# A change to a kernel

A Trainium2 kernel in raw Bass. Each change is traced through the code before it is run; then its result is given, and at the end why.

## The inputs

From the reference program:

~~~python
kernel_name = 'mk_adj_preln_d1_adj_r2_1c3452'
~~~

The reference program's inputs, by name, type and shape:

~~~text
x: float32 [2048, 256]
adj: int32 [2048, 2048]
nodemask: int32 [2048]
L0_gnn_h_target: float32 [2048, 256]
L0_gnn_ln1_scale: float32 [256]
L0_gnn_ln1_bias: float32 [256]
L0_gnn_Wq: float32 [256, 256]
L0_gnn_bq: float32 [256]
L0_gnn_Wk: float32 [256, 256]
L0_gnn_bk: float32 [256]
L0_gnn_Wv: float32 [256, 256]
L0_gnn_bv: float32 [256]
L0_gnn_Wo: float32 [256, 256]
L0_gnn_bo: float32 [256]
L0_gnn_ln2_scale: float32 [256]
L0_gnn_ln2_bias: float32 [256]
L0_gnn_W1: float32 [256, 1024]
L0_gnn_W2: float32 [1024, 256]
~~~

## The kernel

This version passes the check below. Parts that the changes do not touch are left out, as marked.

~~~python
from contextlib import ExitStack
import concourse.bass as bass
from concourse import mybir
F32 = mybir.dt.float32
F32R = mybir.dt.float32r
BF16 = mybir.dt.bfloat16
I32 = mybir.dt.int32
U16 = mybir.dt.uint16
ACT = mybir.ActivationFunctionType
ALU = mybir.AluOpType
AX_X = mybir.AxisListType.X
P = 128
HEADS = 8
HD = 32
# ... lines 15 to 19 left out
CHUNK = 512
TILES = CHUNK // P
RING = 12
# ... lines 23 to 27 left out
def graph_attention(nc, x, adj, nodemask, h_target, ln1_scale, ln1_bias, Wq, bq, Wk, bk, Wv, bv, Wo, bo,
                    ln2_scale, ln2_bias, W1, W2, out):
    S, D = x.shape
    FF = W1.shape[1]
    NCH = S // CHUNK
    ST = S // P
    DC = D // P
    FC = FF // P
    GROUPS = D // P
    PER = P // HD
    PAIRS = PER // 2
    GT = GROUPS * ST
# ... lines 40 to 48 stand in the diff
        c, g, i = place(k)
        return (c * GROUPS + g) * OPS + max(ADDED.index(i) - 1, 0) * PAIRS + pair + 1
    x_rows = x.rearrange("(n p) d -> p n d", p=P)
    ht_rows = h_target.rearrange("(n p) d -> p n d", p=P)
# ... lines 53 to 61 left out
    ht_saved = nc.dram_tensor("ht_saved", [P, ST, D], F32).ap()
    PACK = CHUNK * HEADS // P
    with ExitStack() as ctx:
        def sb(name, shape, dt, scope=ctx):
            return scope.enter_context(nc.sbuf_tensor(name, shape, dt))
        def sem(name):
            return ctx.enter_context(nc.semaphore(name))
        slot = [ctx.enter_context(nc.psum_tensor(f"slot{i}", [P, 2, CHUNK], F32)) for i in range(SLOTS)]
        acc = ctx.enter_context(nc.psum_tensor("acc", [P, 2, CHUNK], F32))
        slot4 = [s[:].rearrange("p a (b c) -> p (a b) c", c=D) for s in slot]
        acc4 = acc[:].rearrange("p a (b c) -> p (a b) c", c=D)
        VECTORS = (ln1_scale, ln1_bias, bk, bq, ln2_scale, ln2_bias, bv)
        NV = DC * len(VECTORS) + ST
        ident = sb("ident", [P, P], F32)
        ones = sb("ones", [P, HD], F32)
        vec_rows = sb("vec_rows", [NV, P], F32)
        columns = sb("columns", [P, NV], F32)
        gamma1, beta1, kbias, qbias_raw, gamma2_col, beta2_col, bv_col = (
            columns[:, DC * n:DC * n + DC] for n in range(len(VECTORS)))
        nodes = sb("nodes", [P, ST], F32)
        qbias = sb("qbias", [P, GROUPS], F32)
        warm = sb("warm", [P, 1], F32)
# ... lines 84 to 104 left out
        htn = sb("htn", [P, ST, D], F32)
        with ExitStack() as late:
            w1_lo = sb("w1_lo", [P, DC, FF], F32R, late)
# ... lines 108 to 120 left out
        with ExitStack() as late:
            w1_hi = sb("w1_hi", [P, DC, FF], F32R, late)
            w2_hi = sb("w2_hi", [P, FC, D], F32R, late)
# ... lines 124 to 163 left out
        probs = sb("probs", [P, RING, 2, CHUNK], F32, att)
        added_up = sb("added_up", [P, PAIRS, 2, CHUNK], F32, att)
        sums_wide = sb("sums_wide", [P, CHUNK], F32, att)
        raw = maskT[:, (LAST - 1) % 2].rearrange("p i t -> p (i t)").bitcast(F32)
        w1_raw = raw[:, 0:DC * FF].rearrange("p (c n) -> p c n", c=DC)
        w2_raw = raw[:, DC * FF:DC * FF + FC * D].rearrange("p (f d) -> p f d", f=FC)
        first = maskT[:, 1].rearrange("p i t -> p (i t)").bitcast(F32)
        bv_wide = first[:, 0:DC * P].rearrange("p (c n) -> p c n", c=DC)
        bo_row = first[:, DC * P:DC * P + D]
        x_in = [sem(f"x_in{c}") for c in range(NCH)]
        x_in_half = [sem(f"x_in_half{h}") for h in range(HALF)]
        ht_in = [sem(f"ht_in{c}") for c in range(NCH)]
# ... lines 176 to 203 left out
        q_projected = sem("q_projected")
        k_hi_out = sem("k_hi_out")
        k_lo_out = sem("k_lo_out")
        v_out = sem("v_out")
# ... lines 208 to 213 stand in the diff
        wo_in = sem("wo_in")
        rows_in = sem("rows_in")
        bv_spread = sem("bv_spread")
        rest_projected = sem("rest_projected")
        rest_made = sem("rest_made")
        adj_in = [sem("adj_in_even"), sem("adj_in_odd")]
        mask_turned = [sem("mask_turned_even"), sem("mask_turned_odd")]
# ... lines 221 to 227 stand in the diff
        context_out = sem("context_out")
        sums_out = sem("sums_out")
        sums_stored = sem("sums_stored")
        sums_in = sem("sums_in")
# ... lines 232 to 240 left out
        w1_hi_made = sem("w1_hi_made")
        w1_lo_made = sem("w1_lo_made")
        w2_hi_made = sem("w2_hi_made")
# ... lines 244 to 258 left out
        warmed = sem("warmed")
# ... lines 260 to 286 left out
        gate = {n: sem(f"gate_{n}") for n in ("sp", "pool", "act", "dve", "pe")}
        block = ctx.enter_context(nc.Block())
        def rows_of(c):
            return slice(c * TILES, (c + 1) * TILES)
        def half_of(h):
            return slice(h * TILES // HALF, (h + 1) * TILES // HALF)
        def cols_of(c):
# ... lines 294 to 299 stand in the diff
            return v.rearrange("(o d) -> o d", o=1).to_broadcast([P, D])
        def load_flag(engine, name):
            engine.wait_ge(flag_made, 2)
            engine.sem_inc(gate[name], 1)
# ... lines 304 to 309 left out
        def source_steps(c):
            return SECOND * (c - 1) + HALF * HALF_STEPS if c else 0
        TARGET_A = 2 * TILES + 1
# ... lines 313 to 318 stand in the diff
        def _(sp):
            def turn_mask(c, t):
                n = c * TILES + t
# ... lines 322 to 330 left out
            def store_sums(c, g):
                G = c * GROUPS + g
                sp.wait_ge(sums_out, G + 1)
                sp.dma_start(sums_saved[g * PER:(g + 1) * PER, cols_of(c)], sums_wide[0:P:HD, :]
# ... lines 335 to 338 left out
            def spread_inverse(c):
# ... lines 340 to 344 left out
                for g in range(GROUPS):
                    heads = inverse_saved[g * PER:(g + 1) * PER, cols_of(c)]
                    sp.dma_start(inverse[:, g, :], heads[:, None, :].to_broadcast([PER, HD, CHUNK])
# ... lines 348 to 352 left out
            def load_queries(c):
                sp.wait_ge(scored, GT * (c - 1))
                sp.wait_ge(q_kept, 32 * NCH)
# ... lines 356 to 364 left out
            sp.dma_start(htn[:, rows_of(0), :], ht_rows[:, rows_of(0), :]).then_inc(ht_in[0], 16)
# ... lines 366 to 370 left out
            for c in range(1, NCH):
                sp.dma_start(htn[:, rows_of(c), :], ht_rows[:, rows_of(c), :]).then_inc(ht_in[c], 16)
# ... lines 373 to 376 left out
            sp.dma_start(ht_saved, htn[:]).then_inc(ht_kept, 16)
# ... lines 378 to 381 left out
            sp.wait_ge(k_lo_out, GROUPS * NCH)
            sp.dma_start(k_hi_saved, k_hi[:].bitcast(F32)).then_inc(kept, 16)
            sp.dma_start(k_lo_saved, k_lo[:].bitcast(F32)).then_inc(kept, 16)
            for c in range(NCH):
# ... lines 386 to 394 left out
                    load_queries(c + 1)
                if c == LAST:
                    sp.wait_ge(masked, UC * c)
# ... lines 398 to 403 stand in the diff
                if c == 0:
# ... lines 405 to 411 stand in the diff
            def store_last(ts, ds, results):
                sp.wait_ge(summed, TILES * LAST + results)
                sp.dma_start(out_rows[:, rows_of(LAST), ds][:, ts, :], result[:, ts, ds]).then_inc(stored, 16)
            for c in range(LAST):
                for half in range(2):
                    ts = slice(half * TILES // 2, (half + 1) * TILES // 2)
                    sp.wait_ge(summed, TILES * c + (half + 1) * TILES // 2)
                    sp.dma_start(out_rows[:, rows_of(c), :][:, ts, :], result[:, ts, :]).then_inc(stored, 16)
                sp.dma_start(xr[:], x_rows[:, rows_of(c + 1), :]).then_inc(x_again, 16)
                if c == LAST - 1:
                    sp.wait_ge(ht_kept, 16)
                    sp.wait_ge(q_kept, 32 * NCH)
                    general = load_flag(sp, "sp")
            store_last(slice(0, TILES), slice(0, P), TILES)
            for half in range(2):
                store_last(slice(half * TILES // 2, (half + 1) * TILES // 2), slice(P, D),
                           TILES + (half + 1) * TILES // 2)
            sp.wait_ge(stored, 32 * LAST + 48)
            with sp.If(general):
# ... lines 431 to 438 left out
                with sp.Fori(0, ST) as j:
                    sp.wait_ge(slow_scored, j * HEADS + 1)
                    sp.sem_inc(gate["sp"], 1)
                    sp.wait_ge(slow_summed, j + 1)
                    sp.sem_inc(gate["sp"], 1)
# ... lines 444 to 447 left out
                    sp.dma_start(slow_y[:], ht_saved[:, bass.ds(j, 1), :].rearrange("p o d -> p (o d)")
                                 ).then_inc(slow_x_in, 16)
                    sp.wait_ge(slow_summed, j + 2)
                    sp.sem_inc(gate["sp"], 1)
# ... lines 452 to 455 left out
        def _(pool):
# ... lines 457 to 462 left out
            nc.gpsimd.memset(ones[:], 1.0).then_inc(made, 1)
# ... lines 464 to 475 left out
            load_adj(1, 0)
            load_adj(1, 1)
            def add_up(c, g, i, pair):
# ... lines 479 to 492 stand in the diff
                cc = context[:, g, cols_of(c)]
                nc.gpsimd.tensor_tensor(cc, cc, inverse[:, g, :], ALU.mult).then_inc(divided, 1)
            wide = [P, TILES, D]
            def make_residual(c, step):
                h = htn[:, rows_of(c), :]
                if step == 0:
# ... lines 499 to 504 stand in the diff
                    pool.wait_ge(residual, 2 * c + 1)
                    nc.gpsimd.tensor_tensor(h, h, rest_row[:, None, :].to_broadcast(wide), ALU.add
                                            ).then_inc(residual, 1)
            for c in range(NCH):
                for g in range(GROUPS):
                    for i in ADDED[1:]:
                        for pair in range(PAIRS):
                            add_up(c, g, i, pair)
                        n = c + 1 + g
                        if i in (ADDED[4], ADDED[6]) and n < NCH and (c or g):
# ... lines 515 to 530 stand in the diff
            general = load_flag(pool, "pool")
            with pool.If(general):
                pool.wait_ge(slow_loaded, 16 * 7)
                with pool.Fori(0, ST) as j:
                    pool.wait_ge(slow_masked, j * (PAIRS * HEADS) + 1)
# ... lines 536 to 539 left out
        def _(act):
# ... lines 541 to 543 left out
            def rectify(ts):
                for t in ts:
# ... lines 546 to 553 left out
            def root_of(ts):
                nc.scalar.activation(rstd[:, ts, :], spread[:, ts, :], ACT.Sqrt).then_inc(rooted_h, 1)
# ... lines 556 to 565 left out
            def normalise(ts):
                for t in ts:
# ... lines 568 to 585 left out
            def values_out(c):
                act.wait_ge(v_projected, c + 1)
                nc.scalar.copy(V[:, rows_of(c), :], slot4[2]).then_inc(v_out, 1)
# ... lines 589 to 610 left out
            nc.scalar.activation(warm[:], ones[:, 0:1], ACT.Sqrt).then_inc(warmed, 1)
# ... lines 612 to 664 left out
            def exponentials(u):
                act.wait_ge(masked, u + 1)
                p = probs[:, u % RING]
                nc.scalar.activation(p, p, ACT.Exp).then_inc(exped, 1)
            def evacuate_context(G):
                c, g = G // GROUPS, G % GROUPS
                act.wait_ge(context_done, G + 1)
                if G == 0:
                    act.wait_ge(q_kept, 32 * NCH)
                nc.scalar.copy(context[:, g, cols_of(c)], acc[:, 0, :]).then_inc(context_out, 1)
            def evacuate_sums(G):
                act.wait_ge(closed, G + 1)
                if G:
                    act.wait_ge(sums_stored, 16 * G)
                nc.scalar.activation(sums_wide[:], acc[:, 1, :], ACT.Copy, bias=FLOOR).then_inc(sums_out, 1)
            def split_weights(step):
                if step == 0:
# ... lines 682 to 700 stand in the diff
                if c == 0:
                    act.wait_ge(w1_lo_made, 1)
                    act.wait_ge(kept, 16 * 3)
                if c >= 2:
# ... lines 705 to 709 left out
            def gelu(c):
                if c:
                    act.wait_ge(narrowed, DC * c)
                for f in range(FC):
                    n = c * FC + f
                    act.wait_ge(widened, n + 1)
                    if n >= 2:
                        act.wait_ge(gelu_lo, n - 1)
# ... lines 718 to 724 stand in the diff
                if c < LAST:
                    y_affine(c + 1)
            general = load_flag(act, "act")
            with act.If(general):
# ... lines 729 to 732 left out
                with act.Fori(0, ST) as j:
                    for h in range(HEADS):
# ... lines 735 to 737 left out
                        for b in range(2):
                            nc.scalar.copy(turned[:, b * (ST // 2):(b + 1) * (ST // 2), :],
                                           slot[b][:].rearrange("p a (i t) -> p (a i) t", t=P)
                                           ).then_inc(slow_copied, 1)
                        if h % PER == PER - 1:
                            act.wait_ge(slow_done, j * HEADS + h + 1)
                            nc.scalar.copy(slow_context[:, h // PER, :], acc[:, 0, 0:P]).then_inc(slow_out, 1)
                    act.wait_ge(slow_y_turned, j + 1)
                    nc.scalar.copy(slow_yT[:].rearrange("p d t -> p (d t)"), slot[2][:, 1, 0:DC * P]
                                   ).then_inc(slow_y_out, 1)
                    act.wait_ge(slow_widened, j + 1)
                    for b in range(2):
                        nc.scalar.activation(slow_hidden[:, b * (FC // 2):(b + 1) * (FC // 2), :],
                                             slot[0][:, b, :].rearrange("p (f t) -> p f t", t=P),
                                             ACT.Gelu_apprx_tanh).then_inc(slow_gelu, 1)
        @block.vector
        def _(dve):
            def row_stats(src, t0, into, into0, signal, done, tiles=TILES):
                for t in range(tiles):
                    nc.vector.bn_stats(stats[:, t, :], src[:, t0 + t, :]).then_inc(signal, 1)
                dve.wait_ge(signal, done + tiles)
                for t in range(tiles):
                    nc.vector.bn_aggr(into[:, into0 + t, :], stats[:, t, :]).then_inc(signal, 1)
                dve.wait_ge(signal, done + 2 * tiles)
            def inverse_root(w, r, signal, done, tiles=TILES):
                step = newton[:, 0:tiles, :]
                nc.vector.reciprocal(r, r).then_inc(signal, 1)
                dve.wait_ge(signal, done + 1)
                nc.vector.tensor_tensor(step, r, r, ALU.mult).then_inc(signal, 1)
# ... lines 767 to 783 left out
            def variances(ts, into0, base, tiles):
                dve.wait_ge(rectified, ts.stop)
# ... lines 786 to 788 left out
                dve.wait_ge(norm_h, base + 2 * tiles + 1)
                nc.vector.tensor_tensor(spread[:, ts, :], spread[:, ts, :], second[:, into0:into0 + tiles, 1:2], ALU.add
                                        ).then_inc(norm_h, 1)
            def scale_rows(ts, into0, base, tiles):
# ... lines 793 to 796 left out
                nc.vector.scalar_tensor_tensor(out=shift[:, ts, :], in0=second[:, into0:into0 + tiles, 0:1], scalar=-1.0,
                                               in1=rstd[:, ts, :], op0=ALU.mult, op1=ALU.mult).then_inc(norm_h, 1)
# ... lines 799 to 808 left out
            def target_stats(c):
                ts, base = rows_of(c), TARGET * c
# ... lines 811 to 814 left out
            def target_scale(c):
                ts, base = rows_of(c), TARGET * c + TARGET_A
                dve.wait_ge(rooted_t, c + 1)
                inverse_root(spread_t[:, ts, :], rstd_t[:, ts, :], norm_t, base)
                nc.vector.scalar_tensor_tensor(out=shift_t[:, ts, :], in0=second_t[:, :, 0:1], scalar=-1.0,
                                               in1=rstd_t[:, ts, :], op0=ALU.mult, op1=ALU.mult).then_inc(norm_t, 1)
# ... lines 821 to 823 left out
            def source_affine(c):
# ... lines 825 to 828 left out
                for d in range(DC):
                    nc.vector.scalar_tensor_tensor(out=hsT[c % 2][:, d, :], in0=slot[0][:, d, :],
                                                   scalar=gamma1[:, d:d + 1], in1=masked_beta[:, d, cols_of(c)],
                                                   op0=ALU.mult, op1=ALU.add).then_inc(x_affine, 1)
            def keys_lo(c):
                for g in range(GROUPS):
                    dve.wait_ge(k_hi_out, GROUPS * c + g + 1)
                    nc.vector.scalar_tensor_tensor(out=k_lo[:, g, cols_of(c)], in0=slot[1][:, g, :],
                                                   scalar=kbias[:, g:g + 1], in1=k_hi[:, g, cols_of(c)].bitcast(F32),
                                                   op0=ALU.add, op1=ALU.subtract).then_inc(k_lo_out, 1)
            def queries_lo(c):
                hi, lo = queries_made(c)
                for g in range(GROUPS):
                    dve.wait_ge(q_hi_out, GROUPS * c + g + 1)
                    nc.vector.scalar_tensor_tensor(out=lo[:, g, :], in0=(acc if c == 0 else slot[1 + c % 2])[:, g, :],
                                                   scalar=qbias[:, g:g + 1], in1=hi[:, g, :].bitcast(F32),
                                                   op0=ALU.add, op1=ALU.subtract).then_inc(q_lo_out, 1)
            def add_rest():
                dve.wait_ge(rows_in, 16 * 3)
                nc.vector.tensor_tensor(rest_row[:], rest_row[:], bo_row, ALU.add).then_inc(rest_made, 1)
                dve.wait_ge(rest_made, 1)
                dve.wait_ge(rest_projected, 1)
                nc.vector.tensor_tensor(rest_row[:], rest_row[:], acc[:, 1, 0:D], ALU.add).then_inc(rest_made, 1)
# ... lines 852 to 856 left out
            nc.vector.tensor_copy(columns[:], acc[:, 0, 0:NV]).then_inc(columns_made, 1)
            dve.wait_ge(columns_made, 1)
            nc.vector.tensor_scalar(nodes[:], columns[:, NV - ST:NV], 1.0, None, ALU.is_equal).then_inc(nodes_made, 1)
# ... lines 860 to 897 left out
            def mask(u):
                k = u // PAIRS
                c, g, i = place(k)
                if u % UC == 0:
                    for n in range((c + 1) * TILES - 2, (c + 1) * TILES):
                        dve.wait_ge(mask_turned[n % 2], 16 * (n // 2 + 1))
# ... lines 904 to 910 stand in the diff
                nc.vector.scalar_tensor_tensor(out=probs[:, u % RING], in0=m, scalar=-HALF_EDGE,
                                               in1=slot[u % SLOTS][:], op0=ALU.add, op1=ALU.min).then_inc(masked, 1)
            for u in range(PAIRS * NT):
# ... lines 914 to 916 left out
            def add_residual(c):
# ... lines 918 to 920 left out
                y = htn[:, rows_of(c), :]
                nc.vector.tensor_tensor(y, src, y, ALU.add).then_inc(mixed, 1)
            va, ne, rs = spread[:, 0:TILES, :], newton[:], rstd[:, 0:TILES, :]
            def y_stats(c):
                dve.wait_ge(mixed, ATTENDED[c][0])
                row_stats(htn, c * TILES, second, 0, norm_y, c * LN2)
            def y_root(c):
                done = c * LN2 + 2 * TILES
                nc.vector.tensor_scalar(va, second[:, :, 1:2], EPS, None, ALU.add).then_inc(norm_y, 1)
# ... lines 930 to 933 left out
                nc.vector.tensor_scalar(rs.bitcast(I32), rs.bitcast(I32), -1, RSQRT_GUESS, ALU.mult, ALU.add
                                        ).then_inc(norm_y, 1)
                dve.wait_ge(norm_y, done + 3)
                for k in range(NEWTON):
# ... lines 938 to 942 left out
                    nc.vector.scalar_tensor_tensor(out=rs, in0=ne, scalar=1.5, in1=rs, op0=ALU.add, op1=ALU.mult
# ... lines 944 to 950 left out
            def turned_y_lo(c):
                for d in range(DC):
                    dve.wait_ge(y_out, 2 * (DC * c + d + 1))
                    nc.vector.tensor_tensor(yT_lo[:, d, :], yT[c % 2][:, d, :], yT_hi[:, d, :].bitcast(F32),
                                            ALU.subtract).then_inc(y_lo_out, 1)
            def split_gelu(c, f):
                dve.wait_ge(gelu_hi, c * FC + f + 1)
                nc.vector.tensor_tensor(g_lo[:, f, :], g_full[:, f % 2, :], g_hi[:, f, :].bitcast(F32),
                                        ALU.subtract).then_inc(gelu_lo, 1)
            def join(c):
                if c:
                    dve.wait_ge(out_turned, 2 * c)
                for d in range(DC):
                    dve.wait_ge(narrowed, DC * c + d + 1)
                    nc.vector.tensor_tensor(out_T[:, d, :], acc[:, d, :], yT[c % 2][:, d, :], ALU.add
                                            ).then_inc(joined, 1)
            def finish(c):
# ... lines 968 to 970 left out
                for t in range(TILES):
                    n = c * TILES + t
                    dve.wait_ge(out_turned, 2 * c + t // 2 + 1)
                    nc.vector.scalar_tensor_tensor(out=result[:, t, :], in0=acc4[:, t, :], scalar=nodes[:, n:n + 1],
                                                   in1=xr[:, t, :], op0=ALU.mult, op1=ALU.add).then_inc(summed, 1)
            def finish_last():
                def join_part(d, at, width):
                    ts = slice(at, at + width)
                    nc.vector.tensor_tensor(out_T[:, d, ts], acc[:, d, ts], yT[LAST % 2][:, d, ts], ALU.add
                                            ).then_inc(joined, 1)
                def result_part(t, d):
                    n, ds = LAST * TILES + t, slice(d * P, (d + 1) * P)
                    nc.vector.scalar_tensor_tensor(out=result[:, t, ds], in0=slot4[0][:, t, ds], scalar=nodes[:, n:n + 1],
                                                   in1=xr[:, t, ds], op0=ALU.mult, op1=ALU.add).then_inc(summed, 1)
                dve.wait_ge(out_turned, 2 * LAST)
                dve.wait_ge(narrowed, DC * LAST + 1)
                join_part(0, 0, CHUNK)
                dve.wait_ge(x_again, 16 * NCH)
# ... lines 989 to 992 left out
                dve.wait_ge(narrowed, DC * NCH)
                for half in range(2):
                    join_part(1, half * CHUNK // 2, CHUNK // 2)
                for half in range(2):
                    dve.wait_ge(out_turned, 2 * LAST + 2 + half)
# ... lines 998 to 1004 stand in the diff
                dve.wait_ge(context_out, GROUPS * NCH)
                for g in range(GROUPS):
                    cc = context[:, g, cols_of(LAST)]
                    nc.vector.tensor_tensor(cc, cc, inverse[:, g, :], ALU.mult).then_inc(last_divided, 1)
            def find_largest():
                dve.wait_ge(inverted, NCH)
# ... lines 1011 to 1029 left out
            for c in range(NCH):
                for f in range(FC):
# ... lines 1032 to 1034 left out
                    elif c == 0 and f == 1:
                        y_apply(1)
                    elif c == 0 and f == 2:
                        invert(LAST)
                    elif c and f == 1:
# ... lines 1040 to 1058 left out
            with dve.If(general):
# ... lines 1060 to 1062 left out
                with dve.Fori(0, ST) as j:
# ... lines 1064 to 1069 left out
                    for h in range(HEADS):
# ... lines 1071 to 1073 left out
                        for b in range(2):
                            nc.vector.scalar_tensor_tensor(out=logits[:, b], in0=slow_adj[:, b], scalar=MASKED,
                                                           in1=slot[b][:].rearrange("p a t -> p (a t)"),
                                                           op0=ALU.mult, op1=ALU.add).then_inc(slow_masked, 1)
                        dve.wait_ge(slow_masked, j * (PAIRS * HEADS) + 2 * h + 3)
# ... lines 1079 to 1083 left out
                        nc.vector.tensor_reduce(slow_sum[:, 0:1], row, AX_X, ALU.add).then_inc(slow_scaled, 1)
# ... lines 1085 to 1095 left out
                    nc.vector.tensor_tensor(y, y, rest_row[:], ALU.add).then_inc(slow_mixed, 1)
                    dve.wait_ge(slow_mixed, base + 2)
                    dve.wait_ge(slow_attended, j + 1)
                    nc.vector.tensor_tensor(y, slot[2][:, 0, 0:D], y, ALU.add).then_inc(slow_mixed, 1)
# ... lines 1100 to 1105 left out
                    nc.vector.tensor_scalar(sv, second[:, 0, 1:2], EPS, None, ALU.add).then_inc(slow_mixed, 1)
# ... lines 1107 to 1127 left out
                    nc.vector.tensor_tensor(y, y, slow_beta[:], ALU.add).then_inc(slow_mixed, 1)
# ... lines 1129 to 1133 left out
                    nc.vector.tensor_tensor(slow_result[:], y, slow_x[:], ALU.add).then_inc(slow_mixed, 1)
                    dve.wait_ge(slow_mixed, base + 13 + 3 * NEWTON)
                    dve.wait_ge(slow_narrowed, j + 1)
                    nc.vector.tensor_tensor(slow_result[:], slot[1][:, 0, 0:D], slow_result[:], ALU.add).then_inc(slow_summed, 1)
        @block.tensor
        def _(pe):
# ... lines 1140 to 1149 left out
            def turn_target(c):
                if c == 0:
                    pe.wait_ge(rest_made, 2)
                elif c == 1:
                    pe.wait_ge(x_affine, DC * NCH)
# ... lines 1155 to 1184 left out
            def queries(c):
                if c == 0:
                    pe.wait_ge(q_scaled, 2)
                elif c == 1:
                    pe.wait_ge(v_out, NCH)
                elif c == 2:
                    pe.wait_ge(k_lo_out, GROUPS * NCH)
# ... lines 1192 to 1203 left out
            pe.transpose(acc[:, 0, 0:NV], vec_rows[:], ident[0:NV, 0:NV]).then_inc(columns_turned, 1)
# ... lines 1205 to 1234 left out
            def scores(k):
                c, g, i = place(k)
                if k == 0:
                    pe.wait_ge(t_affine, DC * NCH)
                    pe.wait_ge(q_lo_out, GROUPS * LAST)
                    pe.wait_ge(k_lo_out, GROUPS * NCH)
                elif k == 1:
                    pe.wait_ge(q_lo_out, GROUPS * NCH)
                    pe.wait_ge(masked, 1)
                else:
                    pe.wait_ge(masked, PAIRS * k - 1)
# ... lines 1246 to 1248 left out
                for n, (keys_part, queries_part) in enumerate(((k_hi, hi), (k_lo, hi), (k_hi, lo))):
                    for j in range(PER):
                        head = slice(HD * j, HD * j + HD)
                        mm = pe.matmul(slot[(PAIRS * k + j // 2) % SLOTS][:, j % 2, :],
                                       keys_part[head, g, i * P:(i + 1) * P], queries_part[head, g, :],
                                       start=(n == 0), stop=(n == 2), tile_position=(HD * j, 0))
                mm.then_inc(scored, 1)
            def weigh(k):
                c, g, i = place(k)
                G = c * GROUPS + g
                pe.wait_ge(exped, PAIRS * (k + 1))
                if k == 0:
                    pe.wait_ge(v_out, NCH)
                elif i == 0:
                    pe.wait_ge(context_out, G)
                for j in range(PER):
                    h = g * PER + j
                    mm = pe.matmul(acc[HD * j:HD * j + HD, 0, :], V[:, i, h * HD:(h + 1) * HD],
                                   probs[:, (PAIRS * k + j // 2) % RING, j % 2, :], start=(i == 0),
# ... lines 1268 to 1294 stand in the diff
                    pass
                elif c == 0:
                    pe.wait_ge(masked, PAIRS * NT - 2)
                elif c == 1:
                    pe.wait_ge(context_out, NCH * GROUPS)
                    pe.wait_ge(sums_out, NCH * GROUPS)
                elif c == 2:
                    pe.wait_ge(masked, PAIRS * NT)
# ... lines 1303 to 1308 left out
                for t in tiles:
                    at = c * CHUNK + t * P
                    for d in range(DC):
                        mm = pe.matmul(dst[:, t, :], context[:, d, at:at + P], wo[:, d, :],
# ... lines 1313 to 1316 left out
            scores(1)
            for k in range(NT):
                if k + 2 < NT:
                    scores(k + 2)
# ... lines 1321 to 1334 stand in the diff
                    pe.wait_ge(y_out, 2 * DC * c)
                if c == 2:
                    pe.wait_ge(mixed, ATTENDED[LAST][0])
                for t in range(TILES):
                    for d in range(DC):
                        mm = pe.transpose(slot[2][:, d, t * P:(t + 1) * P], htn[:, c * TILES + t, d * P:(d + 1) * P],
                                          ident[:])
                mm.then_inc(y_turned, 1)
            def widen(c):
                pe.wait_ge(y_lo_out, DC * (c + 1))
                if c == 0:
                    pe.wait_ge(w1_lo_made, 1)
                    pe.wait_ge(mixed, 2)
                for f in range(FC):
                    if c and f == 2:
                        turn_out(c - 1)
                    if c or f >= 4:
                        pe.wait_ge(gelu_hi, c * FC + f - 3)
                    fs = slice(f * P, (f + 1) * P)
                    for d in range(DC):
                        dst = slot[f % 2][:, f // 2 % 2, :]
                        pe.matmul(dst, w1_hi[:, d, fs], yT_hi[:, d, :], start=(d == 0), stop=False)
                        pe.matmul(dst, w1_hi[:, d, fs], yT_lo[:, d, :], start=False, stop=False)
                        mm = pe.matmul(dst, w1_lo[:, d, fs], yT_hi[:, d, :], start=False, stop=(d == DC - 1))
                    mm.then_inc(widened, 1)
            def narrow_last():
                pe.wait_ge(summed, TILES * LAST)
                for d in range(DC):
                    for f in range(FC):
                        pe.wait_ge(gelu_lo, LAST * FC + f + 1)
                        ds, dst = slice(d * P, (d + 1) * P), acc[:, d, :]
                        pe.matmul(dst, w2_hi[:, f, ds], g_hi[:, f, :], start=(f == 0), stop=False)
                        pe.matmul(dst, w2_hi[:, f, ds], g_lo[:, f, :], start=False, stop=False)
                        mm = pe.matmul(dst, w2_lo[:, f, ds], g_hi[:, f, :], start=False, stop=(f == FC - 1))
                        if d == 1 and f == FC // 2:
# ... lines 1370 to 1374 left out
                for half in range(2):
                    pe.wait_ge(joined, DC * LAST + 2 + half)
                    for t in range(half * TILES // 2, (half + 1) * TILES // 2):
                        mm = pe.transpose(slot4[0][:, t, P:D], out_T[:, 1, t * P:(t + 1) * P], ident[:])
                    mm.then_inc(out_turned, 1)
            def narrow(c):
# ... lines 1381 to 1385 left out
                for f in range(FC):
                    pe.wait_ge(gelu_lo, c * FC + f + 1)
                    for d in range(DC):
                        ds, dst = slice(d * P, (d + 1) * P), acc[:, d, :]
                        pe.matmul(dst, w2_hi[:, f, ds], g_hi[:, f, :], start=(f == 0), stop=False)
                        pe.matmul(dst, w2_hi[:, f, ds], g_lo[:, f, :], start=False, stop=False)
                        mm = pe.matmul(dst, w2_lo[:, f, ds], g_hi[:, f, :], start=False, stop=(f == FC - 1))
                        if f == FC - 1:
                            mm.then_inc(narrowed, 1)
            def turn_out(c):
                pe.wait_ge(joined, DC * (c + 1))
                for t in range(TILES):
                    for d in range(DC):
                        mm = pe.transpose(acc4[:, t, d * P:(d + 1) * P], out_T[:, d, t * P:(t + 1) * P], ident[:])
# ... lines 1400 to 1405 stand in the diff
            for c in range(NCH):
                widen(c)
                if c < LAST:
# ... lines 1409 to 1419 left out
            with pe.If(general):
# ... lines 1421 to 1423 left out
                with pe.Fori(0, ST) as j:
                    pe.wait_ge(slow_q_in, j * 32 + 32)
                    pe.wait_ge(slow_summed, j + 1)
                    for h in range(HEADS):
                        g, head = h // PER, slice(HD * (h % PER), HD * (h % PER) + HD)
                        pe.wait_ge(slow_copied, j * (2 * HEADS) + 2 * h + 1)
                        for n, (qs, ks) in enumerate(((slow_q_hi, k_hi), (slow_q_lo, k_hi), (slow_q_hi, k_lo))):
                            for b in range(2 * PAIRS):
                                mm = pe.matmul(slot[b // 2][:, b % 2, :], qs[head, g, :],
                                               ks[head, g, b * CHUNK:(b + 1) * CHUNK], start=(n == 0), stop=(n == 2),
                                               tile_position=(HD * (h % PER), 0))
                        mm.then_inc(slow_scored, 1)
                        pe.wait_ge(slow_scaled, j * (3 * HEADS) + 3 * h + 3)
                        for i in range(ST):
                            b, at = i // (ST // 2), i % (ST // 2)
                            mm = pe.transpose(slot[b][:, at // TILES, at % TILES * P:(at % TILES + 1) * P],
                                              logits[:, b, at * P:(at + 1) * P], ident[:])
                        mm.then_inc(slow_turned, 1)
                        pe.wait_ge(slow_copied, j * (2 * HEADS) + 2 * h + 3)
                        if h % PER == 0:
                            pe.wait_ge(slow_out, j * GROUPS + h // PER + 1)
# ... lines 1445 to 1488 left out
~~~

## The check

Each version is built for the chip and then run in the instruction-level simulator with its race detector on. The run must end, and the outputs must be finite and agree with the reference within bounds. A version can fail by a data race, a semaphore race, a deadlock, NaN or inf, wrong values, a read of memory that it has not written, or a refusal by the build. The simulator fills memory that was never written with NaN and refuses most reads of bytes that still belong to an earlier tile. The race detector takes semaphore waits and drains, with what follows from them, as order. Queue order serves between TensorE's matmuls and transposes, except in the row-tile case below; on another engine it does not order a compute instruction's write after an earlier compute instruction's read, whatever the distance. It also counts as data races, when nothing orders them, two engines on one PSUM bank and 32-partition quadrant, reads included; two matmuls from different row tiles of one tiling mode into one bank and quadrant; and two Pool instructions in which different Q7 cores both read or both write the same 16 partitions, the cores being counted from each operand's start partition. A wait on an engine's compute instruction covers its earlier compute instructions. Most reads of SBUF or PSUM bytes last written under another tensor's name are refused, padding included.

## Change 1, to the kernel above

~~~diff
--- before.py
+++ after.py
@@ -40,9 +40,13 @@
     NT = NCH * GT
     QSCALE = float(HD) ** -0.5
     LAST = NCH - 1
-    ADDED = [0, 1, 3, 5, 7, 9, 11, 13]
+    ADDED = [0, 1, 2, 4, 7, 9, 11, 13]
     TAKEN = [i for i in range(ST) if i not in ADDED]
     OPS = (len(ADDED) - 1) * PAIRS
+    QUARTERS = [2, 2, 3, 2] * (ST // 4)
+    FIRST = 3
+    QUARTER = CHUNK // 4
+    assert sum(QUARTERS) == 4 * (len(TAKEN) + 1)
     def place(k):
         return k // GT, k % GT // ST, k % ST
     def added_through(k, pair):
@@ -208,6 +212,7 @@
         q_hi_out = sem("q_hi_out")
         q_lo_out = sem("q_lo_out")
         ht_kept = sem("ht_kept")
+        ht_again = sem("ht_again")
         q_kept = sem("q_kept")
         q_again = sem("q_again")
         kept = sem("kept")
@@ -221,7 +226,6 @@
         scored = sem("scored")
         masked = sem("masked")
         exped = sem("exped")
-        used = sem("used")
         added = sem("added")
         context_done = sem("context_done")
         closed = sem("closed")
@@ -294,6 +298,11 @@
             return slice(c * CHUNK, (c + 1) * CHUNK)
         def queries_made(c):
             return (q_hi[c], q_lo[c]) if c < 2 else (q_hi_staged[c - 2], q_lo_staged[c - 2])
+        SPARE = slice(2 * TILES, 4 * TILES)
+        added_spare = htn[:, SPARE, :].rearrange("p t d -> p (t d)").rearrange(
+            "p (a b n) -> p a b n", a=PAIRS, b=2)
+        def added_at(G):
+            return added_up if G % 2 else added_spare
         def packed(saved, c):
             return saved[:, cols_of(c)].rearrange("h (a b) -> h a b", b=PACK)
         def row_vector(v):
@@ -313,6 +322,9 @@
         TARGET = TARGET_A + 5
         LN2 = 2 * TILES + 3 + 3 * NEWTON + TILES
         SLOW_MIX = 8 + 3 * NEWTON + 5
+        SPLITS = 4
+        SPLIT_EVERY = 5
+        SPLIT_FROM = PAIRS * (NT - ST) - 12
         UG = PAIRS * ST
         UC = PAIRS * GT
         @block.sync
@@ -398,6 +410,9 @@
                     sp.dma_start(w1_raw, W1.rearrange("(c p) n -> p c n", p=P)).then_inc(w1_in, 16)
                     sp.dma_start(w2_raw, W2.rearrange("(f p) n -> p f n", p=P)).then_inc(w2_in, 16)
                 store_sums(c, 0)
+                if c == LAST:
+                    sp.wait_ge(ht_kept, 16)
+                    sp.dma_start(htn[:, SPARE, :], ht_saved[:, SPARE, :]).then_inc(ht_again, 16)
                 if c < LAST:
                     turn_mask(c + 1, 2)
                     turn_mask(c + 1, 3)
@@ -405,7 +420,7 @@
                     sp.dma_start(v_saved, V[:]).then_inc(kept, 16)
             store_sums(LAST, 1)
             pack_sums(LAST)
-            sp.wait_ge(used, NT)
+            sp.wait_ge(closed, NCH * GROUPS)
             sp.wait_ge(kept, 16 * 3)
             sp.dma_start(xr[:], x_rows[:, rows_of(0), :]).then_inc(x_again, 16)
             spread_inverse(LAST)
@@ -479,14 +494,18 @@
                 k = (c * GROUPS + g) * ST + i
                 def at(tile):
                     return probs[:, ((k - i + tile) * PAIRS + pair) % RING]
+                G = c * GROUPS + g
+                total = added_at(G)[:, pair]
                 pool.wait_ge(exped, k * PAIRS + pair + 1)
                 if i == ADDED[1]:
-                    if k >= ST:
-                        pool.wait_ge(closed, c * GROUPS + g)
-                    nc.gpsimd.tensor_tensor(added_up[:, pair], at(ADDED[0]), at(i), ALU.add).then_inc(added, 1)
+                    if G == 0:
+                        pool.wait_ge(ht_kept, 16)
+                    elif G >= 2:
+                        pool.wait_ge(closed, G - 1)
+                    nc.gpsimd.tensor_tensor(total, at(ADDED[0]), at(i), ALU.add).then_inc(added, 1)
                 else:
                     pool.wait_ge(added, added_through(k, pair) - PAIRS)
-                    nc.gpsimd.tensor_tensor(added_up[:, pair], added_up[:, pair], at(i), ALU.add).then_inc(added, 1)
+                    nc.gpsimd.tensor_tensor(total, total, at(i), ALU.add).then_inc(added, 1)
             def divide(c, g):
                 pool.wait_ge(inverses_in, 16 * GROUPS * (c + 1))
                 pool.wait_ge(context_out, GROUPS * c + g + 1)
@@ -499,6 +518,8 @@
                     if c == 0:
                         pool.wait_ge(rest_made, 2)
                         pool.wait_ge(ht_kept, 16)
+                    elif c == 2:
+                        pool.wait_ge(ht_again, 16)
                     nc.gpsimd.tensor_tensor(h, h, gamma1_row[:, None, :].to_broadcast(wide), ALU.mult
                                             ).then_inc(residual, 1)
                 else:
@@ -515,16 +536,23 @@
                             load_adj(n, 2 - 2 * g + (i == ADDED[6]))
                         elif i in (ADDED[4], ADDED[6]) and c == 0 and g == 0:
                             load_adj(1, 2 + (i == ADDED[6]))
+                        if c == LAST and g == 1 and i == ADDED[3]:
+                            pool.wait_ge(w1_hi_made, SPLITS)
+                            nc.gpsimd.tensor_tensor(w1_lo[:], w1_raw, w1_hi[:].bitcast(F32), ALU.subtract
+                                                    ).then_inc(w1_lo_made, 1)
                     if c and c < LAST:
                         divide(c - 1, g)
-                    if c < LAST:
-                        make_residual(c, g)
-                    elif g == 0:
+                    elif c == LAST and g == 0:
                         divide(c - 1, 0)
                         divide(c - 1, 1)
-                        pool.wait_ge(w1_hi_made, 1)
-                        nc.gpsimd.tensor_tensor(w1_lo[:], w1_raw, w1_hi[:].bitcast(F32), ALU.subtract
-                                                ).then_inc(w1_lo_made, 1)
+                    if c == 0:
+                        make_residual(0, g)
+                    elif c == 1 and g == 0:
+                        make_residual(1, 0)
+                    elif c == 2 and g == 1:
+                        make_residual(1, 1)
+            make_residual(2, 0)
+            make_residual(2, 1)
             pool.wait_ge(y_lo_out, DC)
             make_residual(LAST, 0)
             make_residual(LAST, 1)
@@ -682,19 +710,24 @@
                     act.wait_ge(w1_in, 16)
                     act.wait_ge(scored, GT * LAST)
                     act.wait_ge(q_kept, 32 * NCH)
-                    nc.scalar.copy(w1_hi[:], w1_raw).then_inc(w1_hi_made, 1)
-                else:
+                elif step == SPLITS:
                     act.wait_ge(w2_in, 16)
-                    nc.scalar.copy(w2_hi[:], w2_raw).then_inc(w2_hi_made, 1)
+                if step < SPLITS:
+                    d, fs = step // 2, slice(step % 2 * FF // 2, (step % 2 + 1) * FF // 2)
+                    nc.scalar.copy(w1_hi[:, d, fs], w1_raw[:, d, fs]).then_inc(w1_hi_made, 1)
+                elif step < 2 * SPLITS:
+                    fs = slice((step - SPLITS) * FC // SPLITS, (step - SPLITS + 1) * FC // SPLITS)
+                    nc.scalar.copy(w2_hi[:, fs, :], w2_raw[:, fs, :]).then_inc(w2_hi_made, 1)
             for u in range(PAIRS * NT):
                 exponentials(u)
                 if u % UG == 1 and u > 1:
                     evacuate_context(u // UG - 1)
-                if u % UG == 5 and u > 5:
+                if u % UG == 7 and u > 7:
                     evacuate_sums(u // UG - 1)
-                if u in (PAIRS * NT - 36, PAIRS * NT - 18):
-                    split_weights(int(u == PAIRS * NT - 18))
+                if u >= SPLIT_FROM and (u - SPLIT_FROM) % SPLIT_EVERY == 0:
+                    split_weights((u - SPLIT_FROM) // SPLIT_EVERY)
             evacuate_context(NCH * GROUPS - 1)
+            nc.scalar.activation(warm[:], columns[:, 0:1], ACT.Gelu_apprx_tanh).then_inc(warmed, 1)
             evacuate_sums(NCH * GROUPS - 1)
             def y_affine(c):
                 act.wait_ge(y_turned, c + 1)
@@ -718,7 +751,6 @@
                     h = slot[f % 2][:, f // 2 % 2, :]
                     nc.scalar.activation(g_full[:, f % 2, :], h, ACT.Gelu_apprx_tanh).then_inc(gelu_full, 1)
                     nc.scalar.activation(g_hi[:, f, :], h, ACT.Gelu_apprx_tanh).then_inc(gelu_hi, 1)
-            nc.scalar.activation(warm[:], columns[:, 0:1], ACT.Gelu_apprx_tanh).then_inc(warmed, 1)
             y_affine(0)
             for c in range(NCH):
                 gelu(c)
@@ -904,7 +936,6 @@
                 dve.wait_ge(scored, k + 1)
                 if u >= RING:
                     previous = (u - RING) // PAIRS
-                    dve.wait_ge(used, previous + 1)
                     if place(previous)[2] in ADDED:
                         dve.wait_ge(added, added_through(previous, u % PAIRS))
                 m = maskT[:, c % 2, i:i + 1, :].bitcast(U16).to_broadcast([P, 2, CHUNK])
@@ -998,7 +1029,7 @@
                     for t in range(half * TILES // 2, (half + 1) * TILES // 2):
                         result_part(t, 1)
             def split_second_weight():
-                dve.wait_ge(w2_hi_made, 1)
+                dve.wait_ge(w2_hi_made, SPLITS)
                 nc.vector.tensor_tensor(w2_lo[:], w2_raw, w2_hi[:].bitcast(F32), ALU.subtract).then_inc(w2_lo_made, 1)
             def divide_last():
                 dve.wait_ge(inverses_in, 16 * GROUPS * NCH)
@@ -1268,27 +1299,30 @@
                                    stop=(i == ST - 1))
                 if i == ST - 1:
                     mm.then_inc(context_done, 1)
-                elif i in ADDED:
-                    mm.then_inc(used, 1)
-            def sum_weights(k, half):
-                c, g, i = place(k)
-                G = c * GROUPS + g
-                ts = slice(half * CHUNK // 2, (half + 1) * CHUNK // 2)
-                first = i == TAKEN[0]
-                if first and G and not half:
+            def sum_part(G, n, low, high):
+                ts = slice(low * QUARTER, high * QUARTER)
+                last = n == len(TAKEN)
+                if last and low == 0:
+                    pe.wait_ge(added, OPS * (G + 1))
+                if n == 0 and low == 0 and G:
                     pe.wait_ge(sums_out, G)
                 for j in range(PER):
-                    mm = pe.matmul(acc[HD * j:HD * j + HD, 1, ts], ones[:],
-                                   probs[:, (PAIRS * k + j // 2) % RING, j % 2, ts],
-                                   start=first and not half, stop=False)
-                if half:
-                    mm.then_inc(used, 1)
-            def close(G):
-                pe.wait_ge(added, OPS * (G + 1))
-                for j in range(PER):
-                    mm = pe.matmul(acc[HD * j:HD * j + HD, 1, :], ones[:], added_up[:, j // 2, j % 2, :],
-                                   start=False, stop=True)
-                mm.then_inc(closed, 1)
+                    if last:
+                        weights = added_at(G)[:, j // 2, j % 2, ts]
+                    else:
+                        weights = probs[:, (PAIRS * (G * ST + TAKEN[n]) + j // 2) % RING, j % 2, ts]
+                    mm = pe.matmul(acc[HD * j:HD * j + HD, 1, ts], ones[:], weights,
+                                   start=(n == 0 and low == 0), stop=last and high == 4)
+                if last and high == 4:
+                    mm.then_inc(closed, 1)
+            def sum_weights(G, at, tiles=range(len(TAKEN) + 1)):
+                visit = (at - FIRST) % ST
+                begin = sum(QUARTERS[(FIRST + v) % ST] for v in range(visit))
+                end = begin + QUARTERS[at]
+                for n in tiles:
+                    low, high = max(begin - 4 * n, 0), min(end - 4 * n, 4)
+                    if low < high:
+                        sum_part(G, n, low, high)
             def attend(c, tiles=range(TILES)):
                 dst = ATTENDED[c][1]
                 if tiles[0]:
@@ -1321,14 +1355,11 @@
                 if k == NT - 2:
                     attend(0)
                 weigh(k)
-                if k and (k - 1) % ST in TAKEN:
-                    sum_weights(k - 1, 1)
-                if k % ST in TAKEN:
-                    sum_weights(k, 0)
-                if k % ST == 1 and k > ST:
-                    close(k // ST - 1)
-            sum_weights(NT - 1, 1)
-            close(NCH * GROUPS - 1)
+                G = k // ST - (k % ST < FIRST)
+                if G >= 0:
+                    sum_weights(G, k % ST)
+            for at in range(FIRST):
+                sum_weights(NCH * GROUPS - 1, at, range(len(TAKEN)))
             def turn_y(c):
                 pe.wait_ge(norm_y, LN2 * (c + 1))
                 if c:
@@ -1400,6 +1431,8 @@
                     if t % 2:
                         mm.then_inc(out_turned, 1)
             attend(2, [0, 1, 2])
+            for at in range(FIRST):
+                sum_weights(NCH * GROUPS - 1, at, [len(TAKEN)])
             turn_y(0)
             attend(2, [3])
             attend(1)
~~~

### Trace

1. Hunks in order.
- ADDED becomes [0,1,2,4,7,9,11,13]. QUARTERS, FIRST and QUARTER are new.
- `ht_again` replaces `used` among the semaphores.
- SPARE is htn rows 8..15. `added_at(G)` picks that view for even G and `added_up` for odd G.
- SPLITS, SPLIT_EVERY and SPLIT_FROM are new.
- SP reloads SPARE, and its wait on `used` becomes one on `closed`.
- Pool alternates totals, delays residuals, and makes `w1_lo` inside the last group.
- ACT copies w1/w2 in eight pieces, evacuates sums at u % UG == 7, and moves the `warm` activation.
- DVE drops the `used` wait and waits for SPLITS pieces of w2.
- PE spreads the weight sums in quarters over acc bank 1, and closes the last group after `attend(2, [0, 1, 2])`.

2. Sizes. HEADS=8, HD=32 and the literal row slices fit D=256, S=2048, FF=1024: NCH=4, ST=16, GROUPS=2, PAIRS=2, DC=2, FC=8, NT=128, UG=32. TAKEN=[3,5,6,8,10,12,14,15] has 8 entries. QUARTERS sums to 9*4=36, and 4*(8+1)=36, so the assert holds. SPARE per partition is 8*256=2048 floats, and PAIRS*2*512=2048. The view stays under htn's own name.

3. Quarter schedule by hand, starting at tile 3.
- at 3: [0,2), at 4: [2,4), giving n0 (tile 3).
- at 5: [4,6), at 6: [6,9), finishing n1 (tile 5) and starting n2 (tile 6).
- at 7: [9,11), at 8: [11,13), finishing n2 and starting n3 (tile 8).
- at 9: [13,15), at 10: [15,18), finishing n3 and starting n4 (tile 10).
- at 11: [18,20), n4 done. at 12 and 13: [20,24), n5 (tile 12).
- at 14: [24,27), at 15: [27,29), finishing n6 (tile 14) and starting n7 (tile 15).
- next 0: [29,31), next 1: [31,33), finishing n7 and starting the total.
- next 2: [33,36), the total's other three quarters.
No part precedes its tile, and `weigh(k)` has already waited `exped >= PAIRS*(k+1)` in the same trip. Each quarter of each tile occurs once.

4. Does dropping `used` let DVE overwrite a ring slot too early? mask(u) for tile k reuses tile k-6. It waits `dve.wait_ge(scored, k + 1)`. scores(k) is issued in trip k-2, behind all sums of trips up to k-3. A tile may therefore lag by at most 3, and the largest lag above is 2 (tiles 6, 8, 15). Example: u=42, k=21 replaces tile 15, whose last quarter is read in trip 17, while scores(21) is issued in trip 19. weigh(15) precedes it too and carries the order after ACT's Exp. The Trainium skill's TensorE page says matmuls complete in program order, so `scored` covers them. Pool's reads of ADDED tiles keep their `added` wait; tile 0 maps to the first add through max(...,0). No race here.

5. PSUM of the sums. Only `n == 0 and low == 0` has start: four matmuls, one per quadrant, columns 0..255 of acc bank 1. Columns 256..511 then find clear bits and overwrite. Later parts add. This is the zero-region rule of the Trainium skill's PSUM page. For the total, quarter 0 gets no stop flag; the part with `high == 4` does. All of these use K=128, so no two row tiles meet in the bank.

6. Can ACT read bank 1 while PE writes it? evacuate_sums(G) waits `closed, G + 1`. PE's next write is n=0 in trip 16(G+1)+3, behind `pe.wait_ge(sums_out, G)` with its own G. ACT reaches that evacuation after u%32==7, which is tile 3; scores of tile 3 were issued in trip 1 of that group. The close comes in trip 2 and of ACT's exps needs only those through tile 2, besides Pool's adds. There is no cycle.

7. Alternating totals. Writing G reuses the buffer of G-2, and `pool.wait_ge(closed, G - 1)` is exactly close(G-2). G=1 is the first use of added_up. G=0 overwrites htn rows 8..15: the save is covered by `pool.wait_ge(ht_kept, 16)`. PE's transposes of htn precede scores(0), which waits `t_affine, DC*NCH`, and Pool's first add waits exped >= 3, reached through scored. PE waits added >= 14*(G+1) before the total.

8. Reload of SPARE. store_sums(3,0) waits sums_out >= 7, so close(6), the last even group, is finished, and with it Pool's writes. ht_saved is complete by `sp.wait_ge(ht_kept, 16)`. make_residual(2,0) waits ht_again, and chunk 3 follows on Pool. Residual order is (0,0),(0,1),(1,0),(1,1),(2,0),(2,1),(3,0),(3,1); step 1 waits 1,3,5,7 in turn. The slow path reads the DRAM copy, which nobody rewrites.

9. Splits. SPLIT_FROM = 2*112-12 = 212. Pieces fall at u=212,217,222,227 for w1 and 232,237,242,247 for w2; u=252 is step 8 and does nothing. Steps 0..3 cover d=0,0,1,1 by halves of 512 columns; w2 slices take two f each. Pool waits for 4 after its adds at i=4 (tile 116), while ACT's fourth is at tile 113. Could SP be holding w1_in? It issues both loads before store_sums(3,0), which needs ACT at u=231, and after masked >= 192. If ACT stops at u=212, DVE can still mask through u=217, since scores(108) precedes weigh(106). The lines before SP's load and the place of invert in DVE's loop are left out; the printed waits show no cycle.

10. The tail. After the loop, at=0 gives n7 quarters 1..2, at=1 quarter 3, at=2 nothing. The later pass gives the total quarter 0, then 1..3, with closed reaching 8. attend(2) sits between them and waits `masked, PAIRS * NT`, which needs no close. Some of its waits are left out. attend(1), which waits sums_out 8, stays behind the close. SP's `closed >= 8` covers every PE read of probs, and Pool's through added. turn_y(0) is still after the close.

11. Small items. The moved `warm` activation precedes evacuate_sums' Copy; the Trainium skill's ScalarE page puts copy in every table set, and the back end inserts loads. It writes only warm. w2_lo waits for all four pieces. ADDED[4] and ADDED[6] are still 7 and 11, so the adjacency loads do not move. Operands on Pool stay in SBUF.

12. Weighing. No printed line leaves a fault. The riskiest new access is DVE's rewrite of a probs slot whose quarters PE sums late; `dve.wait_ge(scored, k + 1)` closes it with one trip to spare. Next is the use of htn rows 8..15, closed by ht_kept, closed and ht_again. The remaining doubt is a stall on w1_in at the earlier u=212, through left-out lines. The forecast is a pass.

Verdict before the run: it passes the check (chance of passing: 77 in 100).

### Result

The version passed the check. It also gave the right result on a Trainium2 chip.

## Why change 1 passed

A near version failed with a data race:

~~~text
RaceCondition: Single-core race (core 0)
READ(probs) without proper synchronization with prior op WRITE(probs) which is Activation instruction #116, but this READ is only synchronized with Activation instructions through #115.
Prior Instruction I-914 : ACT Activation wait:S[masked]>=11 out=[dt.float32@probs_set+10240:[[12288, 128], [1, 1024]]] in=[dt.float32@probs_set+10240:[[12288, 128], [1, 1024]], 0, 1, 0] func=ActivationFunctionType.Exp  update:S[exped]++1
[cut]
~~~

From that version to this one:

~~~diff
--- before.py
+++ after.py
@@ -44,5 +44,5 @@
     TAKEN = [i for i in range(ST) if i not in ADDED]
     OPS = (len(ADDED) - 1) * PAIRS
-    QUARTERS = [2, 2, 2, 3] * (ST // 4)
+    QUARTERS = [2, 2, 3, 2] * (ST // 4)
     FIRST = 3
     QUARTER = CHUNK // 4
@@ -1313,5 +1313,5 @@
                         weights = probs[:, (PAIRS * (G * ST + TAKEN[n]) + j // 2) % RING, j % 2, ts]
                     mm = pe.matmul(acc[HD * j:HD * j + HD, 1, ts], ones[:], weights,
-                                   start=(n == 0 and low == 0), stop=last)
+                                   start=(n == 0 and low == 0), stop=last and high == 4)
                 if last and high == 4:
                     mm.then_inc(closed, 1)
~~~

The tight side is the first read of each summed tile. `weigh(k)` waits `exped >= PAIRS * (k + 1)` and nothing later, so `sum_weights` in trip k may read tile k but not tile k+1. `QUARTERS = [2, 2, 3, 2] * (ST // 4)` gives [0,2), [2,4), [4,6), [6,9) at tiles 3 to 6. Tile 5 starts at quarter 4 in trip 5, tile 6 at quarter 8 in trip 6. Tiles 8, 10, 12, 14 and 15 also start in their own trips: no spare trip.

The near version's [2, 2, 2, 3] also sums to 36, so its assert holds. But tile 3 gets [0,3) and tile 4 gets [3,5). Quarter 4 is `n` = 1, and `TAKEN[1]` is 5. Trip 4 waited only for `exped` 10, while tile 5's first pair is u = 10, whose Exp makes it 11. The message fits: that Exp waits `S[masked]>=11`, writes `probs_set+10240`, which is slot 10 of 1024 elements, and the read is ordered only one Activation short. The reader is likely the sum's matmul; the message names no reader.

On the late side a tile lags at most 2 trips. `dve.wait_ge(scored, k + 1)` allows 3, because matmuls complete in program order (TensorE page). The deciding rule, that a wait covers only what its count reaches, comes from the check's text and the message.

The trace in hindsight. The forecast was right. Step 3 decided it: its hand schedule and the `exped` wait of `weigh(k)` close exactly the read that the near version lost. The riskiest access named in step 12 is the late rewrite, which has one trip to spare; the early read has none, though step 3 had closed it. Step 2's shapes are those of the printed input list. Steps 7, 9 and 10 lean partly on left-out lines. The clean run settles the doubt about a stall on `w1_in` from u = 212 for this build.

To carry over. When work on ring tiles is spread over loop trips by a table of shares, list the cumulative range of every trip and check both ends: no share may touch a tile before the trip whose wait covers it, nor after its slot may be rewritten. A correct total shows neither.
